# A change to a kernel

A Trainium2 kernel in raw Bass. Each change is traced through the code before it is run; then its result is given, and at the end why.

## The inputs

From the reference program:

~~~python
kernel_name = 'mk_conv_preact_d2_conv_nchw256_r2_2fc7af'
~~~

The reference program's inputs, by name, type and shape:

~~~text
x: float32 [4, 128, 48, 48]
L0_conv_w_offset: float32 [27, 128, 3, 3]
L0_conv_b_offset: float32 [27]
L0_conv_w_conv: float32 [128, 128, 3, 3]
L0_conv_b_conv: float32 [128]
L0_conv_gamma: float32 [128]
L0_conv_beta: float32 [128]
L1_conv_weight: float32 [128, 128, 3, 3]
L1_conv_bias: float32 [128]
~~~

## The kernel

This version passes the check below. Parts that the changes do not touch are left out, as marked.

~~~python
import concourse.bass as bass
from concourse import mybir
from contextlib import ExitStack
F32 = mybir.dt.float32
I32 = mybir.dt.int32
ALU = mybir.AluOpType
ACT = mybir.ActivationFunctionType
P = 128
B, H, W = 4, 48, 48
HW = H * W
TAPS = 9
PW = W + 2
TILES = 3
CP = TILES * P
ROWS = CP // W
CHUNKS = HW // CP
ALL = B * CHUNKS
GROUP = 4
EPS = 1e-5
SIDE = H + 1
TABLE = SIDE * SIDE
ROUND = 12582912.0
NEWTON = 3
RSTEPS = 4 + 2 * NEWTON
LERPS = 3 * TILES
STEPS = 16
SHORT_STEPS = 13
BY_TILE = (ALL - 1,)
LERP = 3
def items(c):
    if c in BY_TILE:
        return [(k, (t,)) for t in range(TILES) for k in range(TAPS)]
    return [(k, tuple(range(TILES))) for k in range(TAPS)]
def first_item(c):
    return sum(len(items(i)) for i in range(c))
def tiles_before(c, i):
    return c * TAPS * TILES + sum(len(tiles) for _, tiles in items(c)[:i])
def last_use(c, k, tiles):
    return max(i for i, (tap, ts) in enumerate(items(c)) if tap == k and set(ts) & set(tiles))
def part_count(c):
    return c + (2 if 0 in BY_TILE else 1)
def pos_step(part):
    return (0, SHORT_STEPS)[part] + 1 if 0 in BY_TILE and part < 2 else (SHORT_STEPS if 0 in BY_TILE else 0) + (part - (0 in BY_TILE)) * STEPS + 1
def landed(c, i):
    k, tiles = items(c)[i]
    return 16 * (c * TILES + max(tiles) + 1)
BANDS = 4
BR = H // BANDS
BP = BR * W
HB = BP // 2
HALF = W // 2
XN_PARTS = 2
BAND_ORDER = (1, 0, 3, 2)
MIX = 4
def build(nc, x_d, tab_d, woff_d, wconv_d, w1_d, boff_d, par_d, grid_d, out_d):
    with ExitStack() as ctx:
        def sb(name, shape, dt=F32):
            return ctx.enter_context(nc.sbuf_tensor(name, shape, dt))
        def ps(name):
            return ctx.enter_context(nc.psum_tensor(name, [P, 512], F32))
        def sem(name):
            return ctx.enter_context(nc.semaphore(name))
# ... lines 63 to 77 left out
        params = sb("params", [P, 4])
# ... lines 79 to 82 left out
        mask = sb("mask", [P, TILES, 9])
# ... lines 84 to 99 left out
        dev = sb("dev", [P, 2])
        gscale = sb("gscale", [P, 2 * B])
        gshift = sb("gshift", [P, 2 * B, 17])
        ost = sb("ost", [P, ALL + 1, 6])
        last_stats = sb("last_stats", [P, 9])
        omv = sb("omv", [P, 2])
        wz = sb("wz", [P, TILES, 9])
        rq = sb("rq", [P, 4])
        eps = sb("eps", [P, 1])
        std = sb("std", [P, 2 * B + 1])
        bna = sb("bna", [P, 4])
        OMT = ps("OMT")
        VU = ps("VU")
        TP = (ps("TP0"), ps("TP1"))
        CO = (ps("CO0"), ps("CO1"))
        PA = (ps("PA0"), ps("PA1"))
        OM, OT, ST = OMT[0:27, 0:CP], OMT[:, CP:CP + 96], OMT[:, 500:502]
        VT, UT = VU[0:9, 0:CP], VU[0:9, CP:CP + P]
        MX = ((OMT, VU, *TP), (*CO, *PA))
        x0a_in, x0b_in = sem("x0a_in"), sem("x0b_in")
        xr_in = [sem(f"x{b}_in") for b in range(1, B)]
        wo_in = sem("wo_in")
        gr_in = sem("gr_in")
        wc_in = sem("wc_in")
        w1_in = sem("w1_in")
        consts = sem("consts")
# ... lines 126 to 130 left out
        xn_ready = sem("xn_ready")
# ... lines 132 to 137 left out
        mask_ready = sem("mask_ready")
        idx_ready = sem("idx_ready")
        wt_ready = sem("wt_ready")
# ... lines 141 to 148 left out
        conved = sem("conved")
        out_copied = sem("out_copied")
        index_step = sem("index_step")
        rsqrt_step = sem("rsqrt_step")
        bn_terms = sem("bn_terms")
        warm = sem("warm")
        std_ready = sem("std_ready")
        inv_ready = sem("inv_ready")
        bn_ready = sem("bn_ready")
        w_mixed = sem("w_mixed")
        relued = sem("relued")
# ... lines 160 to 168 left out
        block = ctx.enter_context(nc.Block())
        def interior(t, row, rows):
            return t[:, row:row + rows, 1:1 + W]
        def scale_of(n):
            return gscale[:, n:n + 1]
        def shift_of(n):
            return gshift[:, n, 8:9]
        def rows_of(t, start, n):
            return t[:, start:start + n].rearrange("p (r w) -> p r w", w=W)
        def co_bank(c, t):
            return CO[(c + t) % 2] if c == ALL - 1 else CO[c % 2]
        def add_band(eng, b, j):
            s = b * HW + j * BP
            return eng.tensor_tensor(x[:, s:s + BP], x[:, s:s + BP], o[:, s:s + BP], ALU.add)
        def mix(eng, b, h, m):
            first, rows = (0, BR + 2) if h == 0 else (h * BR + 2, BR)
            src = xn[:, b * PW + first:b * PW + first + rows, :]
            d0, d2 = src[:, :, 0:W:2], src[:, :, 2:PW:2]
            d1, d3 = src[:, :, 1:W:2], src[:, :, 3:PW:2]
            p, q, op = ((d0, d2, ALU.subtract), (d1, d2, ALU.add), (d2, d1, ALU.subtract), (d1, d3, ALU.subtract))[m]
            return eng.tensor_tensor(mixed[:, m, first:first + rows, :], p, q, op)
        @block.sync
        def _(sp):
            sp.dma_start(x[:, 0:HW // 2], x_d[:, 0, 0:HW // 2]).then_inc(x0a_in, 16)
            sp.dma_start(x[:, HW // 2:HW], x_d[:, 0, HW // 2:]).then_inc(x0b_in, 16)
            sp.dma_start(woff[:], woff_d).then_inc(wo_in, 16)
            sp.dma_start(boff[:], boff_d).then_inc(wo_in, 16)
            sp.dma_start(grid[:], grid_d).then_inc(gr_in, 16)
            sp.dma_start(wconv[:], wconv_d).then_inc(wc_in, 16)
            sp.dma_start(params[:], par_d).then_inc(wc_in, 16)
            for b in range(1, B):
                if b > 1:
                    sp.wait_ge(xr_in[b - 2], 16)
                sp.dma_start(x[:, b * HW:(b + 1) * HW], x_d[:, b]).then_inc(xr_in[b - 1], 16)
            sp.dma_start(w1[:], w1_d).then_inc(w1_in, 16)
            for n in range(B * BANDS):
                sp.wait_ge(finished, 2 * n + 2)
                sp.dma_start(out_d[:, n * BP:(n + 1) * BP], x[:, n * BP:(n + 1) * BP]).then_inc(stored, 16)
            sp.wait_ge(stored, 16 * B * BANDS)
        @block.gpsimd
        def _(pl):
            xn4 = xn[:].rearrange("p (b r) w -> p b r w", b=B)
            pl.memset(wz[:], 0.0).then_inc(consts, 1)
            pl.memset(eps[:], EPS).then_inc(consts, 1)
            pl.memset(last_stats[:, 0:1], float(B * HW - P)).then_inc(consts, 1)
            pl.memset(gshift[:], 0.0).then_inc(consts, 1)
            pl.memset(gavg[:], 1.0 / GROUP).then_inc(consts, 1)
            pl.memset(ident[:], 0.0).then_inc(consts, 1)
            gv = gavg[:].rearrange("p (a b) -> p a b", b=GROUP)
            pl.wait_ge(consts, 5)
            pl.affine_select(out=gv, in_=gv, compare_op=ALU.is_ge, fill=0.0, base=0,
                             pattern=[[-GROUP, P // GROUP], [0, GROUP]], channel_multiplier=1).then_inc(consts, 1)
            pl.wait_ge(consts, 7)
            pl.affine_select(out=gv, in_=gv, compare_op=ALU.is_ge, fill=0.0, base=GROUP - 1,
                             pattern=[[GROUP, P // GROUP], [0, GROUP]], channel_multiplier=-1).then_inc(consts, 1)
            pl.affine_select(out=ident[:], in_=ident[:], compare_op=ALU.not_equal, fill=1.0, base=0,
                             pattern=[[-1, P]], channel_multiplier=1).then_inc(consts, 1)
            pl.memset(xn4[:, :, 0:PW:PW - 1, :], 0.0).then_inc(consts, 1)
            pl.memset(xn4[:, :, 1:1 + H, 0:PW:PW - 1], 0.0).then_inc(consts, 1)
            for c in range(ALL):
                pl.wait_ge(idx_ready, 1 if c == 0 else part_count(c))
                for i, (k, tiles) in enumerate(items(c)):
                    if c in BY_TILE and tiles[0]:
                        if c == 0 and tiles[0] == 1 and k == 0:
                            pl.wait_ge(idx_ready, 2)
                        pl.wait_ge(lerped, tiles_before(c, i - TAPS + 1) * LERP)
                    elif c:
                        pl.wait_ge(lerped, tiles_before(c - 1, last_use(c - 1, k, tiles) + 1) * LERP)
                    for t in tiles:
                        pl.indirect_dma_start(
                            out=g[:, k, t].rearrange("p q c -> p (q c)"), out_offset=None, in_=tab_d,
                            in_offset=bass.IndirectOffsetOnAxis(ap=idx[:, c % 2, t, k:k + 1], axis=0),
                        ).then_inc(gathered[k], 16)
            def add(b):
                for j in range(0, BANDS, 2):
                    pl.wait_ge(relued, b * BANDS + (BAND_ORDER.index(j) + 1))
                    add_band(pl, b, j).then_inc(added, 1)
            def mix_band(b, h):
                pl.wait_ge(normed, b * BANDS + (h + 1))
                if b:
                    pl.wait_ge(conv1, MIX * ((b - 1) * BANDS + min(h + 2, BANDS)))
                for m in range(MIX):
                    mix(pl, b, h, m).then_inc(mixed_ready, 1)
            add(0)
            for b in range(B - 1):
                mix_band(b, 1)
                mix_band(b, 2)
                add(b + 1)
                mix_band(b, 3)
                mix_band(b + 1, 0)
            for h in range(1, BANDS):
                mix_band(B - 1, h)
        @block.tensor
        def _(pe):
            def group_mean(n):
                pe.wait_ge(group_terms, 2 * n + 1)
                nc.tensor.matmul(ST[:, 0:1], gavg[:], mv[:, 0:1], start=True, stop=True).then_inc(group_sums, 1)
            def group_var(n):
                pe.wait_ge(group_terms, 2 * n + 2)
                nc.tensor.matmul(ST[:, 1:2], gavg[:], dev[:, 1:2], start=True, stop=True).then_inc(group_sums, 1)
            def shift_sums(b):
                pe.wait_ge(gn_ready, b + 1)
                for k in range(TAPS):
                    last = nc.tensor.matmul(UT, gshift[:, b, 8 - k:17 - k], wconv[:, k, :], start=(k == 0), stop=(k == TAPS - 1))
                last.then_inc(u_summed, 1)
            def warm_up(n):
                for _ in range(n):
                    nc.tensor.matmul(PA[0][:, 0:P], gavg[:], gavg[:], start=True, stop=True)
            def offset_conv(c, taps=range(TAPS), first=0, rows=ROWS):
                row = c // CHUNKS * PW + c % CHUNKS * ROWS + first
                for k in taps:
                    last = nc.tensor.matmul(OM[:, first * W:(first + rows) * W], woff[:, k, :],
                                            xn[:, row + k // 3:row + k // 3 + rows, k % 3:k % 3 + W],
                                            start=(k == 0), stop=(k == TAPS - 1))
                if taps[-1] == TAPS - 1:
                    last.then_inc(om_ready, 1)
            def turn_offsets(part, tiles=range(TILES)):
                pe.wait_ge(om_copied, part + 1)
                for t in tiles:
                    last = nc.tensor.transpose(OT[:, 32 * t:32 * t + 27], om[:, t * P:(t + 1) * P], ident[0:27, 0:27])
                last.then_inc(om_turned, 1)
            def turn_v(c):
                pe.wait_ge(v_ready, c + 1)
                for t in range(TILES):
                    last = nc.tensor.transpose(VT[:, t * P:(t + 1) * P], vsum[:, t, :], ident[:])
                last.then_inc(v_turned, 1)
            def conv_shift(c, t, lo, hi):
                if c + t > 1:
                    pe.wait_ge(out_copied, c + t - 1)
                pe.wait_ge(u_copied, c // CHUNKS + 1)
                pe.wait_ge(v_copied, c + 1)
                nc.tensor.matmul(co_bank(c, t)[:, lo:hi], ut[:, c // CHUNKS % 2, :], vt[:, lo:hi], start=True, stop=False)
            def conv_tap(c, i):
                k, tiles = items(c)[i]
                s = first_item(c) + i
                lo, hi = tiles[0] * P, (tiles[-1] + 1) * P
                if c == ALL - 1 and k == 0:
                    conv_shift(c, tiles[0], lo, hi)
                elif i == 0:
                    conv_shift(c, 0, 0, CP)
                    pe.wait_ge(wcs_ready, c // CHUNKS + 1)
                pe.wait_ge(copied, s + 1)
                nc.tensor.matmul(co_bank(c, tiles[0])[:, lo:hi], wcs[:, c // CHUNKS % 2, k, :], cols[:, s % 2, lo:hi],
                                 start=False, stop=(k == TAPS - 1)).then_inc(conved, 1)
            def turn_tap(c, i):
                k, tiles = items(c)[i]
# ... lines 315 to 318 left out
                for t in tiles:
                    last = nc.tensor.transpose(TP[s % 2][:, t * P:(t + 1) * P], acc[:, s % 3, t, :], ident[:])
                last.then_inc(turned, 1)
            pe.wait_ge(consts, 8)
            group_mean(0)
            group_var(0)
            pe.wait_ge(wo_in, 32)
            pe.wait_ge(xn_ready, 1)
            offset_conv(0)
            pe.wait_ge(consts, 9)
            turn_offsets(0)
            pe.wait_ge(wc_in, 32)
            shift_sums(0)
            pe.wait_ge(u_copied, 1)
            turn_v(0)
            for c in range(ALL):
                b, j = c // CHUNKS + 1, c % CHUNKS
                ahead = c + 1 < ALL
                prep = b < B
                at = (0, 1, 2, 3, 4, 6, 7)
                for k in range(len(items(c))):
                    if ahead and k in at[0:3]:
                        if k == at[0] and c == 0:
                            pe.wait_ge(xn_ready, XN_PARTS)
                        if k == at[0] and j == CHUNKS - 1:
                            pe.wait_ge(xn_ready, 2 * b + XN_PARTS)
                        if k == at[0]:
                            pe.wait_ge(wt_ready, part_count(c))
                        third = at.index(k)
                        offset_conv(c + 1, range(3 * third, 3 * third + 3))
# ... lines 349 to 359 left out
                    if prep and (j, k) == (1, 7):
                        pe.wait_ge(wt_ready, part_count(c + 1))
                        group_mean(b)
                    if prep and (j, k) == (2, 7):
                        pe.wait_ge(wt_ready, part_count(c + 1))
                        group_var(b)
                    if prep and (j, k) == (4, 2):
                        pe.wait_ge(v_copied, c + 1)
                        shift_sums(b)
            conv_tap(ALL - 1, len(items(ALL - 1)) - 1)
            warm_up(12)
            pe.wait_ge(relued, 1)
            warm_up(10)
            def layer1_band(n, h, stats=None):
                if n > 1:
                    pe.wait_ge(finished, 2 * (n - 1))
                for m in range(MIX):
# ... lines 377 to 380 left out
                    for ky in range(3):
                        w = (w1_rows[:, ky, 0], w_plus[:, ky], w_minus[:, ky], w1_rows[:, ky, 2])[m]
                        r = h * BR + ky
                        last = nc.tensor.matmul(MX[h % 2][m][:, 0:HB], w, mixed[:, m, r:r + BR, :], start=(ky == 0), stop=(ky == 2))
                    last.then_inc(conv1, 1)
                    if stats is not None and m == 0:
                        group_mean(stats)
# ... lines 388 to 395 left out
        @block.scalar
        def _(act):
            def norm_xn(b, part):
                first, last = ((0, ROWS + 1), (ROWS + 1, H))[part]
                act.wait_ge(gn_ready, b + 1)
                nc.scalar.activation(interior(xn, b * PW + 1 + first, last - first), rows_of(x, b * HW + first * W, (last - first) * W),
                                     ACT.Identity, scale=scale_of(b), bias=shift_of(b)).then_inc(xn_ready, 1)
            def scale_weights(b):
                act.wait_ge(gn_ready, b + 1)
                act.wait_ge(wc_in, 32)
                if b > 1:
                    act.wait_ge(conved, first_item((b - 1) * CHUNKS))
                nc.scalar.activation(wcs[:, b % 2].rearrange("p k c -> p (k c)"), wconv[:].rearrange("p k c -> p (k c)"),
                                     ACT.Copy, scale=scale_of(b)).then_inc(wcs_ready, 1)
            def copy_u(b):
                act.wait_ge(u_summed, b + 1)
                nc.scalar.activation(ut[:, b % 2, :], UT, ACT.Copy).then_inc(u_copied, 1)
            def copy_offsets(part, lo=0, hi=CP):
                act.wait_ge(om_ready, part + 1)
                nc.scalar.activation(om[:, lo:hi], OM[:, lo:hi], ACT.Identity, bias=boff[:]).then_inc(om_copied, 1)
            def masks(part, lo=0, hi=TILES):
                act.wait_ge(om_turned, part + 1)
                act.wait_ge(index_step, pos_step(part))
                nc.scalar.activation(mask[:, lo:hi], OT.rearrange("p (t n) -> p t n", n=32)[:, lo:hi, 18:27], ACT.Sigmoid).then_inc(mask_ready, 1)
            def deviation_of(n):
                act.wait_ge(group_sums, 2 * n + 2)
                nc.scalar.activation(std[:, n:n + 1], ST[:, 1:2], ACT.Sqrt, bias=eps[:]).then_inc(std_ready, 1)
            def copy_v(c):
                act.wait_ge(v_turned, c + 1)
                if c:
                    act.wait_ge(conved, first_item(c - 1) + 1)
                nc.scalar.activation(vt[:], VT, ACT.Copy).then_inc(v_copied, 1)
            def copy_cols(c, i):
                k, tiles = items(c)[i]
                s = first_item(c) + i
                act.wait_ge(turned, s + 1)
                if s > 1:
                    act.wait_ge(conved, s - 1)
                lo, hi = tiles[0] * P, (tiles[-1] + 1) * P
                nc.scalar.activation(cols[:, s % 2, lo:hi], TP[s % 2][:, lo:hi], ACT.Copy).then_inc(copied, 1)
            def copy_out_tile(t):
                lo, hi = t * P, (t + 1) * P
                act.wait_ge(conved, first_item(ALL - 1) + (t + 1) * TAPS)
                nc.scalar.activation(o[:, (ALL - 1) * CP + lo:(ALL - 1) * CP + hi], co_bank(ALL - 1, t)[:, lo:hi],
                                     ACT.Identity, bias=params[:, 0:1]).then_inc(out_copied, 1)
            def copy_out(c):
                act.wait_ge(conved, first_item(c + 1))
                nc.scalar.activation(o[:, c * CP:(c + 1) * CP], CO[c % 2][:, 0:CP], ACT.Identity, bias=params[:, 0:1]).then_inc(out_copied, 1)
            def scale_tap(c, i):
                k, tiles = items(c)[i]
                s = first_item(c) + i
                act.wait_ge(gathered[k], landed(c, i))
                if s > 1:
                    act.wait_ge(lerped, (tiles_before(c, i - 1) if i else tiles_before(c - 1, len(items(c - 1)) - 1)) * LERP)
                for t in tiles:
                    nc.scalar.activation(PA[s % 2][:, t * P:(t + 1) * P], g[:, k, t, 0, :], ACT.Copy,
                                         scale=wt[:, c % 2, 0, t, k:k + 1]).then_inc(scaled, 1)
            act.wait_ge(consts, 2)
            nc.scalar.activation(mask[:], wz[:], ACT.Sigmoid).then_inc(warm, 1)
            act.wait_ge(x0b_in, 16)
            act.wait_ge(consts, 11)
            norm_xn(0, 0)
            norm_xn(0, 1)
            act.wait_ge(wo_in, 32)
            copy_offsets(0)
            masks(0)
            scale_weights(0)
            copy_u(0)
            copy_v(0)
            for c in range(ALL):
                b, j = c // CHUNKS + 1, c % CHUNKS
                ahead = c + 1 < ALL
                prep = b < B
                at = (0, 1, 2, 3, 4, 6, 7)
                act.wait_ge(wt_ready, part_count(c))
                for k in range(len(items(c))):
                    scale_tap(c, k)
                    if k:
                        copy_cols(c, k - 1)
                    elif c:
                        copy_cols(c - 1, len(items(c - 1)) - 1)
                    if c and k == 1:
                        copy_out(c - 1)
                    if c == ALL - 1 and k == 3:
                        nc.scalar.activation(rq[:, 0:1], eps[:], ACT.Sqrt, bias=eps[:]).then_inc(warm, 1)
                    if c == ALL - 1 and k % TAPS == 1 and k > 1:
                        copy_out_tile(k // TAPS - 1)
                    if ahead and k == at[3]:
                        copy_offsets(part_count(c + 1) - 1)
                    if ahead and k == at[4]:
# ... lines 486 to 493 left out
                    if prep and (j, k) == (4, 5):
                        copy_u(b)
            copy_cols(ALL - 1, len(items(ALL - 1)) - 1)
            copy_out_tile(TILES - 1)
            def relu(b):
                for j in BAND_ORDER:
                    ob = o[:, b * HW + j * BP:b * HW + (j + 1) * BP]
                    nc.scalar.activation(ob, ob, ACT.Relu, scale=bna[:, 0:1], bias=bna[:, 1:2]).then_inc(relued, 1)
            def normalise(b):
                act.wait_ge(gn_ready, b + B + 1)
                for h in range(BANDS):
                    first, last = (h * BR + 1 if h else 0), min((h + 1) * BR + 1, H)
                    nc.scalar.activation(interior(xn, b * PW + first + 1, last - first), rows_of(x, b * HW + first * W, (last - first) * W),
                                         ACT.Identity, scale=scale_of(b + B), bias=shift_of(b + B)).then_inc(normed, 1)
            act.wait_ge(bn_terms, ALL + 6)
            nc.scalar.activation(std[:, 2 * B:], omv[:, 1:2], ACT.Sqrt, bias=eps[:]).then_inc(std_ready, 1)
            act.wait_ge(bn_ready, 2)
            for b in range(B):
                relu(b)
                deviation_of(b + B)
                normalise(b)
        @block.vector
        def _(dve):
            def rsqrt(n, out, var):
                done = [0]
                def step(ins):
                    done[0] += 1
                    ins.then_inc(rsqrt_step, 1)
                    dve.wait_ge(rsqrt_step, n * RSTEPS + done[0])
                v, y, t, nv = (rq[:, i:i + 1] for i in range(4))
                nc.vector.tensor_scalar(nv, var, EPS, -0.5, ALU.add, ALU.mult).then_inc(rsqrt_step, 1)
                done[0] += 1
                step(nc.vector.tensor_scalar(v, var, EPS, None, ALU.add))
                step(nc.vector.tensor_scalar(t.bitcast(I32), v.bitcast(I32), 1, None, ALU.arith_shift_right))
                step(nc.vector.tensor_scalar(y.bitcast(I32), t.bitcast(I32), -1.0, float(0x5F3759DF), ALU.mult, ALU.add))
                for i in range(NEWTON):
                    step(nc.vector.tensor_scalar(t, y, y, nv, ALU.mult, ALU.mult))
                    step(nc.vector.scalar_tensor_tensor(out if i == NEWTON - 1 else y, t, 1.5, y, ALU.add, ALU.mult))
            stats_done = [0]
            def aggregate(slots):
                dve.wait_ge(stats_in, stats_done[0])
                nc.vector.bn_aggr(mv[:], bst[:, 0:slots].rearrange("p a b -> p (a b)")).then_inc(group_terms, 1)
            def deviation(n):
                dve.wait_ge(group_sums, 2 * n + 1)
                dve.wait_ge(group_terms, 2 * n + 1)
                nc.vector.tensor_tensor(dev[:, 0:1], mv[:, 0:1], ST[:, 0:1], ALU.subtract).then_inc(dev_ready, 1)
                dve.wait_ge(dev_ready, n + 1)
                nc.vector.scalar_tensor_tensor(dev[:, 1:2], dev[:, 0:1], dev[:, 0:1], mv[:, 1:2], ALU.mult, ALU.add).then_inc(group_terms, 1)
            stds = [0]
            def inverse_std(n, out):
                stds[0] += 1
                dve.wait_ge(std_ready, stds[0])
                nc.vector.reciprocal(out, std[:, n:n + 1]).then_inc(inv_ready, 1)
                dve.wait_ge(inv_ready, stds[0])
            def group_scale_std(n):
                inverse_std(n, scale_of(n))
                nc.vector.scalar_tensor_tensor(shift_of(n), ST[:, 0:1], -1.0, scale_of(n), ALU.mult, ALU.mult).then_inc(gn_ready, 1)
            def group_scale(n, nr):
                dve.wait_ge(group_sums, 2 * n + 2)
                rsqrt(nr, scale_of(n), ST[:, 1:2])
                nc.vector.scalar_tensor_tensor(shift_of(n), ST[:, 0:1], -1.0, scale_of(n), ALU.mult, ALU.mult).then_inc(gn_ready, 1)
            def statistics(b):
                for j in range(CHUNKS):
                    if b == 0 and j == CHUNKS // 2:
                        dve.wait_ge(x0b_in, 16)
                    nc.vector.bn_stats(bst[:, j, :], x[:, b * HW + j * CP:b * HW + (j + 1) * CP]).then_inc(stats_in, 1)
                stats_done[0] += CHUNKS
                aggregate(CHUNKS)
            steps = [0]
            def indices(c, part, lo=0, hi=TILES):
                def step(ins):
                    steps[0] += 1
                    ins.then_inc(index_step, 1)
                    dve.wait_ge(index_step, steps[0])
                assert steps[0] + 1 == pos_step(part)
                b, j = divmod(c, CHUNKS)
                ot = OT.rearrange("p (t n) -> p t n", n=32)
                n = slice(lo, hi)
                dve.wait_ge(om_turned, part + 1)
                step(nc.vector.tensor_tensor(pos[:, n], ot[:, n, 0:18], grid[:, j, n], ALU.add))
                step(nc.vector.tensor_scalar(pos[:, n], pos[:, n], -1.0, float(H), ALU.max, ALU.min))
                step(nc.vector.tensor_scalar(low[:, n], pos[:, n], -0.5, ROUND, ALU.add, ALU.add))
                step(nc.vector.tensor_scalar(low[:, n], low[:, n], -ROUND, -1.0, ALU.add, ALU.max))
                step(nc.vector.tensor_scalar(low[:, n], low[:, n], float(H - 1), None, ALU.min))
                step(nc.vector.scalar_tensor_tensor(idxf[:, n], low[:, n, 0:9], float(SIDE), low[:, n, 9:18], ALU.mult, ALU.add))
                nc.vector.tensor_scalar(idx[:, c % 2, n], idxf[:, n], float(b * TABLE + SIDE + 1), None, ALU.add).then_inc(idx_ready, 1)
                step(nc.vector.tensor_tensor(frac[:, n], pos[:, n], low[:, n], ALU.subtract))
                step(nc.vector.tensor_scalar(rest[:, n], frac[:, n], -1.0, 1.0, ALU.mult, ALU.add))
                dve.wait_ge(mask_ready, part + 1)
                nc.vector.tensor_tensor(my[:, 0, n], mask[:, n], rest[:, n, 0:9], ALU.mult).then_inc(index_step, 1)
                steps[0] += 1
                step(nc.vector.tensor_tensor(my[:, 1, n], mask[:, n], frac[:, n, 0:9], ALU.mult))
                for q in range(4):
                    last = nc.vector.tensor_tensor(wt[:, c % 2, q, n], my[:, q // 2, n], (frac if q % 2 else rest)[:, n, 9:18], ALU.mult)
                    if q < 3:
                        last.then_inc(index_step, 1)
                        steps[0] += 1
                last.then_inc(wt_ready, 1)
                if hi < TILES:
                    return
                step(nc.vector.tensor_scalar(edge[:], pos[:], -1.0, float(H), ALU.mult, ALU.add))
                step(nc.vector.scalar_tensor_tensor(inside[:], pos[:], 1.0, edge[:], ALU.add, ALU.min))
                step(nc.vector.scalar_tensor_tensor(vm[:], inside[:, :, 0:9], 1.0, mask[:], ALU.min, ALU.mult))
                if c:
                    dve.wait_ge(v_turned, c)
                nc.vector.scalar_tensor_tensor(vsum[:], inside[:, :, 9:18], 1.0, vm[:], ALU.min, ALU.mult).then_inc(v_ready, 1)
            def tile_statistics(t):
                dve.wait_ge(out_copied, ALL + t)
                out = last_stats[:, 3:9] if t == TILES - 1 else ost[:, ALL - 1 + t, :]
                lo = (ALL - 1) * CP + t * P
                nc.vector.bn_stats(out, o[:, lo:lo + P]).then_inc(bn_terms, 1)
            def out_statistics(c):
                dve.wait_ge(out_copied, c + 1)
                nc.vector.bn_stats(ost[:, c, :], o[:, c * CP:(c + 1) * CP]).then_inc(bn_terms, 1)
            def lerp_tap(c, i):
                k, tiles = items(c)[i]
                s = first_item(c) + i
                done = tiles_before(c, i)
                dve.wait_ge(gathered[k], landed(c, i))
                dve.wait_ge(scaled, done + len(tiles))
                for q in range(1, 4):
                    for n, t in enumerate(tiles):
                        if q > 1:
                            dve.wait_ge(lerped, done * LERP + (q - 2) * len(tiles) + n + 1)
                        if q == 3 and n == 0 and s > 2:
                            dve.wait_ge(turned, s - 2)
                        a = PA[s % 2][:, t * P:(t + 1) * P]
                        nc.vector.scalar_tensor_tensor(acc[:, s % 3, t, :] if q == 3 else a, g[:, k, t, q, :],
                                                       wt[:, c % 2, q, t, k:k + 1], a, ALU.mult, ALU.add).then_inc(lerped, 1)
            dve.wait_ge(x0a_in, 16)
            statistics(0)
            deviation(0)
            group_scale(0, 0)
            dve.wait_ge(gr_in, 16)
            dve.wait_ge(warm, 1)
            indices(0, 0)
            for c in range(ALL):
                b, j = c // CHUNKS + 1, c % CHUNKS
                prep = b < B
                at = (0, 1, 2, 3, 4, 6, 7)
                for k in range(len(items(c))):
                    lerp_tap(c, k)
                    if c and k == 2:
                        out_statistics(c - 1)
                    if c == ALL - 1 and k % TAPS == 2 and k > 2:
                        tile_statistics(k // TAPS - 1)
                    if c == ALL - 1 and k == 2 * TAPS + 3:
                        dve.wait_ge(bn_terms, ALL + 1)
                        nc.vector.bn_aggr(omv[:], ost[:].rearrange("p a b -> p (a b)")).then_inc(bn_terms, 1)
                    if c == ALL - 1 and k == 2 * TAPS + 4:
                        dve.wait_ge(bn_terms, ALL + 2)
                        nc.vector.tensor_scalar(last_stats[:, 1:2], omv[:, 0:1], 1.0, None, ALU.mult).then_inc(bn_terms, 1)
                        nc.vector.tensor_scalar(last_stats[:, 2:3], omv[:, 1:2], float(B * HW - P), None, ALU.mult).then_inc(bn_terms, 1)
                    if c + 1 < ALL and k == at[4]:
                        indices(c + 1, part_count(c + 1) - 1)
                    if prep and (j, k) == (1, 5):
                        dve.wait_ge(xr_in[b - 1], 16)
                        statistics(b)
                    if prep and (j, k) == (2, 5):
                        deviation(b)
                    if prep and (j, k) == (3, 5):
                        group_scale(b, b)
                    if c == ALL - 2 and k == 6:
                        dve.wait_ge(w1_in, 16)
                        nc.vector.tensor_scalar(w_outer, w1_rows[:, :, 0], 0.5, None, ALU.mult).then_inc(w_mixed, 1)
                        dve.wait_ge(w_mixed, 1)
                        nc.vector.scalar_tensor_tensor(w_outer, w1_rows[:, :, 2], 0.5, w_outer, ALU.mult, ALU.add).then_inc(w_mixed, 1)
                        dve.wait_ge(w_mixed, 2)
                        nc.vector.scalar_tensor_tensor(w_plus, w1_rows[:, :, 1], 0.5, w_outer, ALU.mult, ALU.add).then_inc(w_mixed, 1)
                        nc.vector.scalar_tensor_tensor(w_minus, w1_rows[:, :, 1], -0.5, w_outer, ALU.mult, ALU.add).then_inc(w_mixed, 1)
            tile_statistics(TILES - 1)
            dve.wait_ge(bn_terms, ALL + 4 + 1)
            dve.wait_ge(wc_in, 32)
            nc.vector.bn_aggr(omv[:], last_stats[:]).then_inc(bn_terms, 1)
            inverse_std(2 * B, bna[:, 2:3])
            nc.vector.scalar_tensor_tensor(bna[:, 3:4], bna[:, 2:3], -1.0, params[:, 1:2], ALU.mult, ALU.mult).then_inc(bn_terms, 1)
            nc.vector.tensor_tensor(bna[:, 0:1], bna[:, 2:3], params[:, 1:2], ALU.mult).then_inc(bn_ready, 1)
            dve.wait_ge(bn_terms, ALL + 7)
            nc.vector.scalar_tensor_tensor(bna[:, 1:2], omv[:, 0:1], bna[:, 3:4], params[:, 2:3], ALU.mult, ALU.add).then_inc(bn_ready, 1)
            def sums(b):
                def pieces(j):
                    for i in range(2):
                        s = b * HW + j * BP + i * HB
                        nc.vector.bn_stats(bst[:, 2 * j + i, :], x[:, s:s + HB]).then_inc(stats_in, 1)
                for j in range(1, BANDS, 2):
                    dve.wait_ge(relued, b * BANDS + (BAND_ORDER.index(j) + 1))
                    add_band(nc.vector, b, j).then_inc(summed, 1)
                    dve.wait_ge(summed, b * (BANDS // 2) + (j // 2 + 1))
                    pieces(j)
                for j in range(0, BANDS, 2):
                    dve.wait_ge(added, b * (BANDS // 2) + (j // 2 + 1))
                    pieces(j)
                stats_done[0] += 2 * BANDS
                aggregate(2 * BANDS)
            def finish(n, h):
                pairs = x[:, n * BP:(n + 1) * BP].rearrange("p (i two) -> p i two", two=2)
                even, odd = pairs[:, :, 0], pairs[:, :, 1]
                m0, m1, m2, m3 = (t[:, 0:HB] for t in MX[h % 2])
                s = n * 4
                dve.wait_ge(conv1, MIX * n + 2)
                nc.vector.scalar_tensor_tensor(even, m1, params[:, 3:4], even, ALU.add, ALU.add).then_inc(unmixed, 1)
                nc.vector.scalar_tensor_tensor(odd, m1, params[:, 3:4], odd, ALU.add, ALU.add).then_inc(unmixed, 1)
                dve.wait_ge(unmixed, s + 1)
                nc.vector.tensor_tensor(even, even, m0, ALU.add).then_inc(unmixed, 1)
                dve.wait_ge(conv1, MIX * n + 3)
                dve.wait_ge(unmixed, s + 2)
                nc.vector.tensor_tensor(odd, odd, m2, ALU.subtract).then_inc(unmixed, 1)
                dve.wait_ge(unmixed, s + 3)
                nc.vector.tensor_tensor(even, even, m2, ALU.add).then_inc(finished, 1)
                dve.wait_ge(conv1, MIX * n + 4)
                dve.wait_ge(unmixed, s + 4)
                nc.vector.tensor_tensor(odd, odd, m3, ALU.subtract).then_inc(finished, 1)
            sums(0)
            deviation(B)
            group_scale_std(B)
            dve.wait_ge(normed, 1)
            for m in range(MIX):
                mix(nc.vector, 0, 0, m).then_inc(mixed0, 1)
            for b in range(B - 1):
                finish(b * BANDS, 0)
                sums(b + 1)
                finish(b * BANDS + 1, 1)
                deviation(b + B + 1)
                group_scale_std(b + B + 1)
                finish(b * BANDS + 2, 2)
                finish(b * BANDS + 3, 3)
            for h in range(BANDS):
                finish((B - 1) * BANDS + h, h)
def kernel(x, L0_conv_w_offset, L0_conv_b_offset, L0_conv_w_conv, L0_conv_b_conv, L0_conv_gamma, L0_conv_beta,
# ... lines 723 to 726 left out
    def taps_first(w):
        return np.ascontiguousarray(np.transpose(w, (1, 2, 3, 0))).reshape(P, TAPS, w.shape[0])
# ... lines 729 to 748 left out
    aps = [nc.dram_tensor(name, a.shape, F32, kind="ExternalInput").ap() for name, a in arrays.items()]
    out = nc.dram_tensor("out_dram", (P, B * HW), F32, kind="ExternalOutput").ap()
# ... lines 751 to 755 left out
~~~

## The check

Each version is built for the chip and then run in the instruction-level simulator with its race detector on. The run must end, and the outputs must be finite and agree with the reference within bounds. A version can fail by a data race, a semaphore race, a deadlock, NaN or inf, wrong values, a read of memory that it has not written, or a refusal by the build. The simulator fills memory that was never written with NaN and refuses most reads of bytes that still belong to an earlier tile. The race detector takes semaphore waits and drains, with what follows from them, as order. Queue order serves between TensorE's matmuls and transposes, except in the row-tile case below; on another engine it does not order a compute instruction's write after an earlier compute instruction's read, whatever the distance. It also counts as data races, when nothing orders them, two engines on one PSUM bank and 32-partition quadrant, reads included; two matmuls from different row tiles of one tiling mode into one bank and quadrant; and two Pool instructions in which different Q7 cores both read or both write the same 16 partitions, the cores being counted from each operand's start partition. A wait on an engine's compute instruction covers its earlier compute instructions. Most reads of SBUF or PSUM bytes last written under another tensor's name are refused, padding included.

## Change 1, to the kernel above

~~~diff
--- before.py
+++ after.py
@@ -25,7 +25,8 @@
 LERPS = 3 * TILES
 STEPS = 16
 SHORT_STEPS = 13
-BY_TILE = (ALL - 1,)
+TILE_ROWS = 3
+BY_TILE = (0,)
 LERP = 3
 def items(c):
     if c in BY_TILE:
@@ -49,7 +50,7 @@
 BP = BR * W
 HB = BP // 2
 HALF = W // 2
-XN_PARTS = 2
+XN_PARTS = 3
 BAND_ORDER = (1, 0, 3, 2)
 MIX = 4
 def build(nc, x_d, tab_d, woff_d, wconv_d, w1_d, boff_d, par_d, grid_d, out_d):
@@ -100,8 +101,7 @@
         dev = sb("dev", [P, 2])
         gscale = sb("gscale", [P, 2 * B])
         gshift = sb("gshift", [P, 2 * B, 17])
-        ost = sb("ost", [P, ALL + 1, 6])
-        last_stats = sb("last_stats", [P, 9])
+        ost = sb("ost", [P, ALL, 6])
         omv = sb("omv", [P, 2])
         wz = sb("wz", [P, TILES, 9])
         rq = sb("rq", [P, 4])
@@ -116,7 +116,7 @@
         OM, OT, ST = OMT[0:27, 0:CP], OMT[:, CP:CP + 96], OMT[:, 500:502]
         VT, UT = VU[0:9, 0:CP], VU[0:9, CP:CP + P]
         MX = ((OMT, VU, *TP), (*CO, *PA))
-        x0a_in, x0b_in = sem("x0a_in"), sem("x0b_in")
+        x0a_in, x0b_in, x0c_in = sem("x0a_in"), sem("x0b_in"), sem("x0c_in")
         xr_in = [sem(f"x{b}_in") for b in range(1, B)]
         wo_in = sem("wo_in")
         gr_in = sem("gr_in")
@@ -176,7 +176,7 @@
         def rows_of(t, start, n):
             return t[:, start:start + n].rearrange("p (r w) -> p r w", w=W)
         def co_bank(c, t):
-            return CO[(c + t) % 2] if c == ALL - 1 else CO[c % 2]
+            return CO[(c + t) % 2] if c == ALL - 1 and c in BY_TILE else CO[c % 2]
         def add_band(eng, b, j):
             s = b * HW + j * BP
             return eng.tensor_tensor(x[:, s:s + BP], x[:, s:s + BP], o[:, s:s + BP], ALU.add)
@@ -189,8 +189,8 @@
             return eng.tensor_tensor(mixed[:, m, first:first + rows, :], p, q, op)
         @block.sync
         def _(sp):
-            sp.dma_start(x[:, 0:HW // 2], x_d[:, 0, 0:HW // 2]).then_inc(x0a_in, 16)
-            sp.dma_start(x[:, HW // 2:HW], x_d[:, 0, HW // 2:]).then_inc(x0b_in, 16)
+            sp.dma_start(x[:, 0:HW // 3], x_d[:, 0, 0:HW // 3]).then_inc(x0a_in, 16)
+            sp.dma_start(x[:, 2 * HW // 3:HW], x_d[:, 0, 2 * HW // 3:]).then_inc(x0c_in, 16)
             sp.dma_start(woff[:], woff_d).then_inc(wo_in, 16)
             sp.dma_start(boff[:], boff_d).then_inc(wo_in, 16)
             sp.dma_start(grid[:], grid_d).then_inc(gr_in, 16)
@@ -210,15 +210,14 @@
             xn4 = xn[:].rearrange("p (b r) w -> p b r w", b=B)
             pl.memset(wz[:], 0.0).then_inc(consts, 1)
             pl.memset(eps[:], EPS).then_inc(consts, 1)
-            pl.memset(last_stats[:, 0:1], float(B * HW - P)).then_inc(consts, 1)
             pl.memset(gshift[:], 0.0).then_inc(consts, 1)
             pl.memset(gavg[:], 1.0 / GROUP).then_inc(consts, 1)
             pl.memset(ident[:], 0.0).then_inc(consts, 1)
             gv = gavg[:].rearrange("p (a b) -> p a b", b=GROUP)
-            pl.wait_ge(consts, 5)
+            pl.wait_ge(consts, 4)
             pl.affine_select(out=gv, in_=gv, compare_op=ALU.is_ge, fill=0.0, base=0,
                              pattern=[[-GROUP, P // GROUP], [0, GROUP]], channel_multiplier=1).then_inc(consts, 1)
-            pl.wait_ge(consts, 7)
+            pl.wait_ge(consts, 6)
             pl.affine_select(out=gv, in_=gv, compare_op=ALU.is_ge, fill=0.0, base=GROUP - 1,
                              pattern=[[GROUP, P // GROUP], [0, GROUP]], channel_multiplier=-1).then_inc(consts, 1)
             pl.affine_select(out=ident[:], in_=ident[:], compare_op=ALU.not_equal, fill=1.0, base=0,
@@ -293,8 +292,10 @@
                     last = nc.tensor.transpose(VT[:, t * P:(t + 1) * P], vsum[:, t, :], ident[:])
                 last.then_inc(v_turned, 1)
             def conv_shift(c, t, lo, hi):
-                if c + t > 1:
+                if c == ALL - 1:
                     pe.wait_ge(out_copied, c + t - 1)
+                elif c > 1:
+                    pe.wait_ge(out_copied, c - 1)
                 pe.wait_ge(u_copied, c // CHUNKS + 1)
                 pe.wait_ge(v_copied, c + 1)
                 nc.tensor.matmul(co_bank(c, t)[:, lo:hi], ut[:, c // CHUNKS % 2, :], vt[:, lo:hi], start=True, stop=False)
@@ -302,10 +303,9 @@
                 k, tiles = items(c)[i]
                 s = first_item(c) + i
                 lo, hi = tiles[0] * P, (tiles[-1] + 1) * P
-                if c == ALL - 1 and k == 0:
+                if k == 0:
                     conv_shift(c, tiles[0], lo, hi)
-                elif i == 0:
-                    conv_shift(c, 0, 0, CP)
+                if i == 0:
                     pe.wait_ge(wcs_ready, c // CHUNKS + 1)
                 pe.wait_ge(copied, s + 1)
                 nc.tensor.matmul(co_bank(c, tiles[0])[:, lo:hi], wcs[:, c // CHUNKS % 2, k, :], cols[:, s % 2, lo:hi],
@@ -319,14 +319,19 @@
                 for t in tiles:
                     last = nc.tensor.transpose(TP[s % 2][:, t * P:(t + 1) * P], acc[:, s % 3, t, :], ident[:])
                 last.then_inc(turned, 1)
-            pe.wait_ge(consts, 8)
+            pe.wait_ge(consts, 7)
+            warm_up(11)
             group_mean(0)
             group_var(0)
             pe.wait_ge(wo_in, 32)
             pe.wait_ge(xn_ready, 1)
-            offset_conv(0)
-            pe.wait_ge(consts, 9)
-            turn_offsets(0)
+            offset_conv(0, first=0, rows=TILE_ROWS)
+            pe.wait_ge(consts, 8)
+            turn_offsets(0, (0,))
+            pe.wait_ge(mask_ready, 1)
+            pe.wait_ge(xn_ready, 2)
+            offset_conv(0, first=TILE_ROWS, rows=ROWS - TILE_ROWS)
+            turn_offsets(1, (1, 2))
             pe.wait_ge(wc_in, 32)
             shift_sums(0)
             pe.wait_ge(u_copied, 1)
@@ -335,7 +340,7 @@
                 b, j = c // CHUNKS + 1, c % CHUNKS
                 ahead = c + 1 < ALL
                 prep = b < B
-                at = (0, 1, 2, 3, 4, 6, 7)
+                at = (9, 10, 11, 12, 13, 16, 17) if c == 0 else (0, 1, 2, 3, 4, 6, 7)
                 for k in range(len(items(c))):
                     if ahead and k in at[0:3]:
                         if k == at[0] and c == 0:
@@ -367,9 +372,6 @@
                         pe.wait_ge(v_copied, c + 1)
                         shift_sums(b)
             conv_tap(ALL - 1, len(items(ALL - 1)) - 1)
-            warm_up(12)
-            pe.wait_ge(relued, 1)
-            warm_up(10)
             def layer1_band(n, h, stats=None):
                 if n > 1:
                     pe.wait_ge(finished, 2 * (n - 1))
@@ -396,7 +398,7 @@
         @block.scalar
         def _(act):
             def norm_xn(b, part):
-                first, last = ((0, ROWS + 1), (ROWS + 1, H))[part]
+                first, last = (((0, TILE_ROWS + 1), (TILE_ROWS + 1, ROWS + 1), (ROWS + 1, H)) if b == 0 else ((0, ROWS + 1), (ROWS + 1, H)))[part]
                 act.wait_ge(gn_ready, b + 1)
                 nc.scalar.activation(interior(xn, b * PW + 1 + first, last - first), rows_of(x, b * HW + first * W, (last - first) * W),
                                      ACT.Identity, scale=scale_of(b), bias=shift_of(b)).then_inc(xn_ready, 1)
@@ -433,11 +435,6 @@
                     act.wait_ge(conved, s - 1)
                 lo, hi = tiles[0] * P, (tiles[-1] + 1) * P
                 nc.scalar.activation(cols[:, s % 2, lo:hi], TP[s % 2][:, lo:hi], ACT.Copy).then_inc(copied, 1)
-            def copy_out_tile(t):
-                lo, hi = t * P, (t + 1) * P
-                act.wait_ge(conved, first_item(ALL - 1) + (t + 1) * TAPS)
-                nc.scalar.activation(o[:, (ALL - 1) * CP + lo:(ALL - 1) * CP + hi], co_bank(ALL - 1, t)[:, lo:hi],
-                                     ACT.Identity, bias=params[:, 0:1]).then_inc(out_copied, 1)
             def copy_out(c):
                 act.wait_ge(conved, first_item(c + 1))
                 nc.scalar.activation(o[:, c * CP:(c + 1) * CP], CO[c % 2][:, 0:CP], ACT.Identity, bias=params[:, 0:1]).then_inc(out_copied, 1)
@@ -450,25 +447,34 @@
                 for t in tiles:
                     nc.scalar.activation(PA[s % 2][:, t * P:(t + 1) * P], g[:, k, t, 0, :], ACT.Copy,
                                          scale=wt[:, c % 2, 0, t, k:k + 1]).then_inc(scaled, 1)
+            act.dma_start(x[:, HW // 3:2 * HW // 3], x_d[:, 0, HW // 3:2 * HW // 3]).then_inc(x0b_in, 16)
             act.wait_ge(consts, 2)
-            nc.scalar.activation(mask[:], wz[:], ACT.Sigmoid).then_inc(warm, 1)
-            act.wait_ge(x0b_in, 16)
-            act.wait_ge(consts, 11)
+            nc.scalar.activation(mask[:, 0, 0:1], wz[:, 0, 0:1], ACT.Sqrt, bias=eps[:])
+            deviation_of(0)
+            act.wait_ge(consts, 10)
             norm_xn(0, 0)
+            nc.scalar.activation(mask[:, 2], wz[:, 2], ACT.Sigmoid).then_inc(warm, 1)
+            act.wait_ge(wo_in, 32)
+            copy_offsets(0, 0, TILE_ROWS * W)
             norm_xn(0, 1)
-            act.wait_ge(wo_in, 32)
-            copy_offsets(0)
-            masks(0)
+            masks(0, 0, 1)
+            norm_xn(0, 2)
+            act.wait_ge(wt_ready, 1)
+            copy_offsets(1, TILE_ROWS * W, CP)
+            scale_tap(0, 0)
+            scale_tap(0, 1)
+            masks(1, 1, TILES)
             scale_weights(0)
             copy_u(0)
             copy_v(0)
+            copy_cols(0, 0)
             for c in range(ALL):
                 b, j = c // CHUNKS + 1, c % CHUNKS
                 ahead = c + 1 < ALL
                 prep = b < B
-                at = (0, 1, 2, 3, 4, 6, 7)
+                at = (9, 10, 11, 12, 13, 16, 17) if c == 0 else (0, 1, 2, 3, 4, 6, 7)
                 act.wait_ge(wt_ready, part_count(c))
-                for k in range(len(items(c))):
+                for k in range(2 if c == 0 else 0, len(items(c))):
                     scale_tap(c, k)
                     if k:
                         copy_cols(c, k - 1)
@@ -476,10 +482,6 @@
                         copy_cols(c - 1, len(items(c - 1)) - 1)
                     if c and k == 1:
                         copy_out(c - 1)
-                    if c == ALL - 1 and k == 3:
-                        nc.scalar.activation(rq[:, 0:1], eps[:], ACT.Sqrt, bias=eps[:]).then_inc(warm, 1)
-                    if c == ALL - 1 and k % TAPS == 1 and k > 1:
-                        copy_out_tile(k // TAPS - 1)
                     if ahead and k == at[3]:
                         copy_offsets(part_count(c + 1) - 1)
                     if ahead and k == at[4]:
@@ -494,7 +496,7 @@
                     if prep and (j, k) == (4, 5):
                         copy_u(b)
             copy_cols(ALL - 1, len(items(ALL - 1)) - 1)
-            copy_out_tile(TILES - 1)
+            copy_out(ALL - 1)
             def relu(b):
                 for j in BAND_ORDER:
                     ob = o[:, b * HW + j * BP:b * HW + (j + 1) * BP]
@@ -505,12 +507,9 @@
                     first, last = (h * BR + 1 if h else 0), min((h + 1) * BR + 1, H)
                     nc.scalar.activation(interior(xn, b * PW + first + 1, last - first), rows_of(x, b * HW + first * W, (last - first) * W),
                                          ACT.Identity, scale=scale_of(b + B), bias=shift_of(b + B)).then_inc(normed, 1)
-            act.wait_ge(bn_terms, ALL + 6)
-            nc.scalar.activation(std[:, 2 * B:], omv[:, 1:2], ACT.Sqrt, bias=eps[:]).then_inc(std_ready, 1)
-            act.wait_ge(bn_ready, 2)
+            act.wait_ge(bn_ready, 1)
             for b in range(B):
                 relu(b)
-                deviation_of(b + B)
                 normalise(b)
         @block.vector
         def _(dve):
@@ -554,8 +553,10 @@
                 nc.vector.scalar_tensor_tensor(shift_of(n), ST[:, 0:1], -1.0, scale_of(n), ALU.mult, ALU.mult).then_inc(gn_ready, 1)
             def statistics(b):
                 for j in range(CHUNKS):
-                    if b == 0 and j == CHUNKS // 2:
+                    if b == 0 and j == CHUNKS // 3:
                         dve.wait_ge(x0b_in, 16)
+                    if b == 0 and j == 2 * CHUNKS // 3:
+                        dve.wait_ge(x0c_in, 16)
                     nc.vector.bn_stats(bst[:, j, :], x[:, b * HW + j * CP:b * HW + (j + 1) * CP]).then_inc(stats_in, 1)
                 stats_done[0] += CHUNKS
                 aggregate(CHUNKS)
@@ -597,11 +598,6 @@
                 if c:
                     dve.wait_ge(v_turned, c)
                 nc.vector.scalar_tensor_tensor(vsum[:], inside[:, :, 9:18], 1.0, vm[:], ALU.min, ALU.mult).then_inc(v_ready, 1)
-            def tile_statistics(t):
-                dve.wait_ge(out_copied, ALL + t)
-                out = last_stats[:, 3:9] if t == TILES - 1 else ost[:, ALL - 1 + t, :]
-                lo = (ALL - 1) * CP + t * P
-                nc.vector.bn_stats(out, o[:, lo:lo + P]).then_inc(bn_terms, 1)
             def out_statistics(c):
                 dve.wait_ge(out_copied, c + 1)
                 nc.vector.bn_stats(ost[:, c, :], o[:, c * CP:(c + 1) * CP]).then_inc(bn_terms, 1)
@@ -623,27 +619,20 @@
             dve.wait_ge(x0a_in, 16)
             statistics(0)
             deviation(0)
-            group_scale(0, 0)
+            group_scale_std(0)
             dve.wait_ge(gr_in, 16)
             dve.wait_ge(warm, 1)
-            indices(0, 0)
+            indices(0, 0, 0, 1)
             for c in range(ALL):
                 b, j = c // CHUNKS + 1, c % CHUNKS
                 prep = b < B
-                at = (0, 1, 2, 3, 4, 6, 7)
+                at = (9, 10, 11, 12, 13, 16, 17) if c == 0 else (0, 1, 2, 3, 4, 6, 7)
                 for k in range(len(items(c))):
                     lerp_tap(c, k)
+                    if c == 0 and k == 1:
+                        indices(0, 1, 1, TILES)
                     if c and k == 2:
                         out_statistics(c - 1)
-                    if c == ALL - 1 and k % TAPS == 2 and k > 2:
-                        tile_statistics(k // TAPS - 1)
-                    if c == ALL - 1 and k == 2 * TAPS + 3:
-                        dve.wait_ge(bn_terms, ALL + 1)
-                        nc.vector.bn_aggr(omv[:], ost[:].rearrange("p a b -> p (a b)")).then_inc(bn_terms, 1)
-                    if c == ALL - 1 and k == 2 * TAPS + 4:
-                        dve.wait_ge(bn_terms, ALL + 2)
-                        nc.vector.tensor_scalar(last_stats[:, 1:2], omv[:, 0:1], 1.0, None, ALU.mult).then_inc(bn_terms, 1)
-                        nc.vector.tensor_scalar(last_stats[:, 2:3], omv[:, 1:2], float(B * HW - P), None, ALU.mult).then_inc(bn_terms, 1)
                     if c + 1 < ALL and k == at[4]:
                         indices(c + 1, part_count(c + 1) - 1)
                     if prep and (j, k) == (1, 5):
@@ -652,7 +641,7 @@
                     if prep and (j, k) == (2, 5):
                         deviation(b)
                     if prep and (j, k) == (3, 5):
-                        group_scale(b, b)
+                        group_scale(b, b - 1)
                     if c == ALL - 2 and k == 6:
                         dve.wait_ge(w1_in, 16)
                         nc.vector.tensor_scalar(w_outer, w1_rows[:, :, 0], 0.5, None, ALU.mult).then_inc(w_mixed, 1)
@@ -661,15 +650,17 @@
                         dve.wait_ge(w_mixed, 2)
                         nc.vector.scalar_tensor_tensor(w_plus, w1_rows[:, :, 1], 0.5, w_outer, ALU.mult, ALU.add).then_inc(w_mixed, 1)
                         nc.vector.scalar_tensor_tensor(w_minus, w1_rows[:, :, 1], -0.5, w_outer, ALU.mult, ALU.add).then_inc(w_mixed, 1)
-            tile_statistics(TILES - 1)
-            dve.wait_ge(bn_terms, ALL + 4 + 1)
+            out_statistics(ALL - 1)
+            dve.wait_ge(bn_terms, ALL)
             dve.wait_ge(wc_in, 32)
-            nc.vector.bn_aggr(omv[:], last_stats[:]).then_inc(bn_terms, 1)
-            inverse_std(2 * B, bna[:, 2:3])
-            nc.vector.scalar_tensor_tensor(bna[:, 3:4], bna[:, 2:3], -1.0, params[:, 1:2], ALU.mult, ALU.mult).then_inc(bn_terms, 1)
-            nc.vector.tensor_tensor(bna[:, 0:1], bna[:, 2:3], params[:, 1:2], ALU.mult).then_inc(bn_ready, 1)
-            dve.wait_ge(bn_terms, ALL + 7)
-            nc.vector.scalar_tensor_tensor(bna[:, 1:2], omv[:, 0:1], bna[:, 3:4], params[:, 2:3], ALU.mult, ALU.add).then_inc(bn_ready, 1)
+            nc.vector.bn_aggr(omv[:], ost[:].rearrange("p a b -> p (a b)")).then_inc(bn_terms, 1)
+            dve.wait_ge(bn_terms, ALL + 1)
+            rsqrt(B, bna[:, 2:3], omv[:, 1:2])
+            nc.vector.tensor_tensor(bna[:, 0:1], bna[:, 2:3], params[:, 1:2], ALU.mult).then_inc(bn_terms, 1)
+            dve.wait_ge(bn_terms, ALL + 2)
+            nc.vector.tensor_tensor(bna[:, 2:3], omv[:, 0:1], bna[:, 0:1], ALU.mult).then_inc(bn_terms, 1)
+            dve.wait_ge(bn_terms, ALL + 3)
+            nc.vector.tensor_tensor(bna[:, 1:2], params[:, 2:3], bna[:, 2:3], ALU.subtract).then_inc(bn_ready, 1)
             def sums(b):
                 def pieces(j):
                     for i in range(2):
@@ -705,7 +696,7 @@
                 nc.vector.tensor_tensor(odd, odd, m3, ALU.subtract).then_inc(finished, 1)
             sums(0)
             deviation(B)
-            group_scale_std(B)
+            group_scale(B, B + 1)
             dve.wait_ge(normed, 1)
             for m in range(MIX):
                 mix(nc.vector, 0, 0, m).then_inc(mixed0, 1)
@@ -714,7 +705,7 @@
                 sums(b + 1)
                 finish(b * BANDS + 1, 1)
                 deviation(b + B + 1)
-                group_scale_std(b + B + 1)
+                group_scale(b + B + 1, b + B + 2)
                 finish(b * BANDS + 2, 2)
                 finish(b * BANDS + 3, 3)
             for h in range(BANDS):
~~~

### Trace

1. The diff in order.
 - Constants: `BY_TILE` goes from (23,) to (0,); `TILE_ROWS = 3` is new; `XN_PARTS` goes 2 to 3.
 - Allocations: `ost` loses a slot, `last_stats` goes, `x0c_in` is added. `co_bank` gains a condition.
 - SP loads: x batch 0 comes in thirds, the middle one from ACT. Pool drops one memset, so the `consts` waits shift.
 - PE: `conv_shift` waits, `conv_tap` conditions, `warm_up(11)`, offset conv 0 in two parts (OMT bank), new `at` for c=0, tail warm-ups removed.
 - ACT: three-part `norm_xn`, `copy_out_tile` removed, Sqrt warm, `deviation_of(0)`, two taps scaled early, tail Sqrt removed.
 - DVE: x0c wait, tile statistics removed, `group_scale_std(0)`, split `indices`, `group_scale(b, b - 1)`, output norm by `rsqrt(B, ...)`, second norm by `group_scale(B, B + 1)` and `group_scale(b + B + 1, b + B + 2)`.

2. Sizes: HW=2304, CP=384, CHUNKS=6, ALL=24. With `BY_TILE=(0,)`, items(0) has 27 entries and the others 9, so first_item(1)=27. `part_count(c)` = c+2. `pos_step`: part 0 is 1, part 1 is 14, part 2 is 30. The short `indices` counts 8 steps up to `rest`, 2 for `my`, 3 for `wt`: 13. The full one adds 3: 16. The assert holds.

3. Pool constants: wz 1, eps 2, gshift 3, gavg 4, ident 5, first select 6 after a wait of 4, second gavg select 7 and ident select 8 after a wait of 6, borders 9 and 10. PE waits 7 for gavg and 8 for ident; ACT waits 10 for borders. All match what is read.

4. Loads: HW//3=768 is two chunks. DVE waits x0a, then x0b at j=2, x0c at j=4. ACT's `norm_xn` no longer waits on a load, but `gn_ready` 1 follows DVE's waits on all three, so the bytes are ordered. The DMA from ACT is plain, which the Trainium skill's DMA page allows there.

5. Is the unsignalled Sqrt write to `mask[:, 0, 0:1]` ordered before `masks(0, 0, 1)`? The latter waits om_turned 1, which needs om_copied 1, signalled by a later ACT instruction; that wait covers earlier ACT work. The Sigmoid on `mask[:, 2]` precedes `masks(1, 1, TILES)` in the same manner. wz and eps are covered by consts 2. Closed.

6. OMT bank at start. group_mean writes ST column 0; DVE `deviation` reads it after group_sums 1; group_var follows group_terms 2. ACT `deviation_of(0)` reads after group_sums 2, and DVE reads ST again only after std_ready 1. PE then writes OMT after xn_ready 1, which follows gn_ready 1. No two engines meet in the bank. gshift's memset precedes the DVE write through consts 7 and group_sums.

7. Split offset conv. Rows 0-2 need input rows 0-3; part 0 normalises `TILE_ROWS + 1` = 4. It gives 144 columns, and tile 0 needs 128. PE restarts the bank after mask_ready 1; `masks(0)` waits index_step 1, so both DVE's pos read and ACT's mask read are done. Rows 3-7 need input up to row 8, part 1 gives rows 4-8, xn_ready 2. Tile 1 reads om 128:384, with 128:144 from the first copy. Later PE waits on 3 and 2b+3 fit three parts plus two per batch. Closed.

8. Could the new order lock? ACT: copy_offsets(1) needs wt_ready 1 (DVE part 0). scale_tap(0,0),(0,1) need gathers of tile 0, started on idx_ready 1. DVE lerps taps 0 and 1 and runs `indices(0, 1, 1, TILES)`, needing om_turned 2 and mask_ready 2; ACT's `masks(1)` needs index_step 14, which is DVE's first step there. v_ready 1 follows, then turn_v, copy_v. `copy_cols(0, 0)` needs turned 1, whose issue is in a partly omitted PE stretch. The printed lines show no cycle.

9. Gathers at c=0: item i≥9 waits lerped (i-8)*3, so items up to i-9, the same tap's previous tile, are done; `landed` is 16, 32, 48. For c=1 the wait uses last_use 18+k. No mixing of increments in flight on one `gathered[k]` ahead of its waiter.

10. CO banks at c=0: three conv_shift groups with start=True in CO[0], one after another per tile. The Trainium skill's PSUM page says start clears the bank's bits and not its data; each tile's taps are finished before the next shift, so sums survive. For c=23, t=0 the wait is out_copied 22, meaning copies 0..21; bank 1's last reader is copy 21. For 1<c<23 it waits c-1, the same rule.

11. Now the rsqrt counting. `step` does `dve.wait_ge(rsqrt_step, n * RSTEPS + done[0])`, RSTEPS = 4+6 = 10, and each call makes exactly 10 increments: nv, v, t, y and six Newton steps. Hence call number m must carry n=m. Which calls exist? `group_scale_std(0)` replaces `group_scale(0, 0)` and makes no rsqrt. In the loop, `group_scale(b, b - 1)` runs for b=1,2,3 at j=3, k=5: n=0, 1, 2. First: first wait 2, total after 10. Middle: waits 12..20. Last: waits 22..30, total 30.

12. After the loop: `rsqrt(B, bna[:, 2:3], omv[:, 1:2])` with B=4. It is the fourth call, so n=3 would fit. nv raises the count to 31, v to 32; the wait is 4*10+2 = 42. Does anything else add to `rsqrt_step`? The vector block is printed in full and only `rsqrt` increments it; the increments after this wait lie behind it on the same queue. The other omitted lines of `build` are PE, ACT and declaration stretches; no printed line there touches this semaphore. So 42 is never reached.

13. Effect: DVE stops, bn_ready stays 0, ACT stops at `act.wait_ge(bn_ready, 1)`, no `relued`, and Pool's `add(0)` and SP's `finished` wait too. Later calls with n=5..8 share the offset of one.

14. Remaining places: out_statistics(23) waits out_copied 24, which `copy_out(23)` supplies; bn_terms 24 then 25 fit. The bna arithmetic (scale, mean*scale, shift minus it) is right in form and would signal bn_ready once.

15. Weighing: no unordered access or unwritten read was found before the output normalisation, and the rsqrt wait of 42 against 32 holds on every schedule. The forecast is a hang at the fourth rsqrt call on the vector engine.

Verdict before the run: it deadlocks (chance of passing: 3 in 100).

### Result

The version deadlocked.

~~~text
DeadlockException: Deadlock detected!
simulate(): machine quiescent with 76 timeline(s) still parked — deadlock:
  core 0 I-12082: parked on SemWait { wait: SyncWait { sync_type: semaphore, id: 145, ant_name: Some("rsqrt_step"), wait_mode: sem_ge_imm, wait_value: Some(42), wait_reg: None }, receive_overhead_ns: 7 }
  core 0 I-2309: parked on SemWait { wait: SyncWait { sync_type: semaphore, id: 152, ant_name: Some("relued"), wait_mode: sem_ge_imm, wait_value: Some(2), wait_reg: None }, receive_overhead_ns: 35 }
[cut]
~~~

## Trying a fix

Steps 11 and 12 found it: the `rsqrt_step` wait of 42 in the message comes from `rsqrt(B, ...)`, fourth call, where 32 is reachable. The parked `relued` wait of 2 is downstream. Call number 3 is `B - 1`; the second norm's calls must follow as 4 to 7.

~~~diff
--- before.py
+++ after.py
@@ -656,5 +656,5 @@
             nc.vector.bn_aggr(omv[:], ost[:].rearrange("p a b -> p (a b)")).then_inc(bn_terms, 1)
             dve.wait_ge(bn_terms, ALL + 1)
-            rsqrt(B, bna[:, 2:3], omv[:, 1:2])
+            rsqrt(B - 1, bna[:, 2:3], omv[:, 1:2])
             nc.vector.tensor_tensor(bna[:, 0:1], bna[:, 2:3], params[:, 1:2], ALU.mult).then_inc(bn_terms, 1)
             dve.wait_ge(bn_terms, ALL + 2)
@@ -697,5 +697,5 @@
             sums(0)
             deviation(B)
-            group_scale(B, B + 1)
+            group_scale(B, B)
             dve.wait_ge(normed, 1)
             for m in range(MIX):
@@ -706,5 +706,5 @@
                 finish(b * BANDS + 1, 1)
                 deviation(b + B + 1)
-                group_scale(b + B + 1, b + B + 2)
+                group_scale(b + B + 1, b + B + 1)
                 finish(b * BANDS + 2, 2)
                 finish(b * BANDS + 3, 3)
~~~

The calls now carry 0 to 7 in program order, so each call's last wait equals ten times the calls made, from 10 up to 80. Only semaphore arithmetic changes. The remaining risk is the second normalisation, which the hang hid: its orders on the bank of `ST` rest partly on left-out lines of the tensor engine. The printed counts of `bn_terms` and `group_terms` fit, so a pass is likely. Chance of passing: 88 in 100.

The patched version passed the check.

The run confirms that the corrected numbers let the kernel end with right outputs; it was not run on a chip. The patch cures the fault, adds no order and gives up no part of the change. The hunks were run together, so none is proven alone. The orders on the bank of `ST` rest partly on left-out lines, and the check found nothing there. No other printed place needs mending.

## Why change 1 failed

The code decides it: `rsqrt` takes its call number by hand, and `n` must equal the number of calls made before. Before the change the calls carried 0 to 3 through `group_scale(0, 0)` and `group_scale(b, b)`, and the later norms went through `inverse_std`, which keeps its own count in `stds`. A chip would hang too: the Trainium skill's page on debugging hangs lists an unsatisfiable semaphore wait as a cause. That is not run.

The trace in hindsight. The forecast was right. Step 12 decided it, after the recount of increments per call in step 11, and both hold. One slip in step 7 changes nothing: by `om[:, t * P:(t + 1) * P]` tile 1 reads om 128:256, and 128:384 is what tiles 1 and 2 read together. Step 8 rested partly on left-out PE lines. The first run stopped at the fourth `rsqrt` call, but the patched version keeps the split start, gathers and banks and passed, so the closings on them also hold there. The later calls that step 13 named, n = 5 to 8, carry 4 to 7 in the patched version.

To carry over. When a change removes or adds a call whose waits are computed from a hand-passed call number, recount the numbers of all later calls against the increments made before them.
